# A change to a kernel

A Trainium2 kernel in raw Bass. Each change is traced through the code before it is run; then its result is given, and at the end why.

## The inputs

The reference program's inputs, by name, type and shape:

~~~text
x: float32 [4, 512, 512]
ctx_2048: float32 [4, 512, 512]
mask_1x1xSxS2_fc1: float32 [1, 1, 512, 512]
mask_Bx1xSxS2_ff1: float32 [4, 1, 512, 512]
mask_BxS2_bf1: bool [4, 512]
L0_xattn_ln1_s: float32 [512]
L0_xattn_ln1_b: float32 [512]
L0_xattn_w_qkv: float32 [512, 1536]
L0_xattn_b_qkv: float32 [1536]
L0_xattn_w_ao: float32 [512, 512]
L0_xattn_b_ao: float32 [512]
L0_xattn_ln2_s: float32 [512]
L0_xattn_ln2_b: float32 [512]
L0_xattn_w_q: float32 [512, 512]
L0_xattn_b_q: float32 [512]
L0_xattn_w_kv: float32 [512, 1024]
L0_xattn_b_kv: float32 [1024]
L0_xattn_w_co: float32 [512, 512]
L0_xattn_b_co: float32 [512]
L0_xattn_ln3_s: float32 [512]
L0_xattn_ln3_b: float32 [512]
L0_xattn_w1: float32 [512, 2048]
L0_xattn_b1: float32 [2048]
L0_xattn_w2: float32 [2048, 512]
L0_xattn_b2: float32 [512]
L1_xattn_ln1_w: float32 [512]
L1_xattn_ln1_b: float32 [512]
L1_xattn_q_w: float32 [512, 512]
L1_xattn_q_b: float32 [512]
L1_xattn_k_w: float32 [512, 512]
L1_xattn_k_b: float32 [512]
L1_xattn_v_w: float32 [512, 512]
L1_xattn_v_b: float32 [512]
L1_xattn_cproj_w: float32 [512, 512]
L1_xattn_cproj_b: float32 [512]
L1_xattn_ln2_w: float32 [512]
L1_xattn_ln2_b: float32 [512]
L1_xattn_fc_w: float32 [512, 2048]
L1_xattn_fc_b: float32 [2048]
L1_xattn_proj_w: float32 [2048, 512]
L1_xattn_proj_b: float32 [512]
~~~

## The kernel

This version passes the check below. Parts that the changes do not touch are left out, as marked.

~~~python
import concourse.bass as bass
from concourse import mybir
from contextlib import ExitStack
P = 128
B, S, D = 4, 512, 512
HEADS, HD = 16, 32
HID = 4 * D
KT = D // P
TT = S // P
G = P // HD
NG = HEADS // G
EPS = 1e-5
SCALE = HD ** -0.5
MASKED = 1.7014118346046923e38
QUADS = NG * TT
ITEMS = QUADS * G
UP = HID // 2 // P
SLOTS = 4
RAW = 4
XIN = 6
PROBS = 2 * G
KINDS = ["self", "cross", "mlp", "keys", "mlp"]
UNITS = len(KINDS) * B
OPENS, ENDS = (0, 3 * B), (2 * B - 1, 4 * B - 1)
CHAINS = (range(0, 2 * B), range(3 * B, 4 * B))
SETS = 13
ROLE_ORDER = [[2, 1, 0, 3] if i == 1 else [0, 1, 2, 3] for i in range(SETS)]
HELD = [[0, 1, 2, 3]] * 2 + [[2, 1, 0, 3]] * 6 + [[0, 1, 2, 3]] * 5
EARLY = 5
LOW_ON_DVE = [(0, 0), (0, 1), (0, 3), (7, 2), (7, 3)] + [(i, slot) for i in (1, 2, 8) for slot in (2, 1, 0)] + [(1, 3)] + [(i, slot) for i in (3, 4, 5, 6, 9, 10, 11, 12) for slot in (2, 3)]
TURN_AT = UP + 3
OUT_AT = 6
RING = 3
CTX_AT = {2: -1, 10: 0, 13: 1, 14: 2}
def attends(u):
    return KINDS[u // B] != "mlp"
def splits(job):
    return job[0] in "qk" and KINDS[job[1] // B] == "keys"
def body_of(u):
    return u if u < 2 * B else u - B
def unit_of(body):
    return body if body < 2 * B else body + B
def mlp_of(u):
    return u - 2 * B if u < 3 * B else u - 3 * B
def half_of(u, part):
    return (u + part) % 2
def set_of(u, part=0):
    return [0, 1, 2 + u % B + part, 7, 8 + u % B + part][u // B]
def y_buffer(u):
    kind = KINDS[u // B]
    return (u + 1) % 2 if kind == "self" else u % 2 if kind == "mlp" else 0
def jobs_in(u, s):
    own = [("q", u, 1), ("k", u, 1), ("q", u, 2), ("k", u, 2), ("k", u, 3), ("q", u, 3)]
    if u in OPENS:
        if s < 2:
            return [("v", u, 2 * s), ("v", u, 2 * s + 1)]
        if s < 10:
            return [own[(0, 1, 4, 3, 2, 5)[s - 2]]] if s < 8 else []
    if s < OUT_AT:
        return [own[s]]
    if s < OUT_AT + TT:
        return [("o", u - 1, s - OUT_AT)]
    n = u + 1
    if u in ENDS:
        return [("u", n, s - 10)] if s < 10 + EARLY else []
    return [[("v", n, 0)], [("v", n, 1)], [("v", n, 2)], [("k", n, 0)], [("q", n, 0)], [("v", n, 3)]][s - 10]
def tile_in(u, s):
    n = u + 1
    if attends(n) and KINDS[n // B] != "self":
        return ("e", n, s - 5) if 5 <= s < 9 else ("l", n, s - 9) if 9 <= s < 13 else None
    first = 5 if u in ENDS else 6
    return ("l", n, s - first) if first <= s < first + TT else None
def row_tile_in(u, s):
    tile = tile_in(u, s)
    return tile if tile and tile[0] == "l" else None
def stats_in(u, s):
    n = u + 1
    if attends(n) and KINDS[n // B] != "self":
        return ("l", n, (5, 6, 9, 10).index(s)) if s in (5, 6, 9, 10) else None
    return row_tile_in(u, s + 2)
def highs_in(u, s):
    own = set_of(u)
    if u in OPENS:
        return [(own, 3, s - 2)] if 2 <= s < 2 + KT else []
    if u == B:
        return [(own, 3, s - 14)] if s >= 14 else []
    if u == B + 1:
        return [(own, 3, s + 2)] if s < 2 else []
    if u == B - 1 or u in ENDS:
        n = own + 1
        if 2 <= s < 2 + 3 * KT:
            return [(n, ROLE_ORDER[n][(s - 2) // KT], (s - 2) % KT)]
    return []
class Plan:
    def __init__(self):
        self.t_no, self.a_no, self.d_no, self.split_no = {}, {}, {}, {}
        self.x_no, self.ln_no = {}, {}
        self.bank_of, self.before = {}, {}
        on = [None] * 8
        def entry(key):
            self.t_no[key] = len(self.t_no)
        def tile(key):
            entry(key)
            self.x_no[key] = len(self.x_no)
            if key[0] == "l":
                self.ln_no[key] = len(self.ln_no)
        def job(key, bank):
            numbers = self.d_no if key[0] in "od" else self.a_no
            numbers[key] = len(numbers)
            if splits(key):
                self.split_no[key] = len(self.split_no)
            self.before[key] = on[bank]
            self.bank_of[key] = bank
            on[bank] = key
        def ups(u, first, end):
            for m in range(first, end):
                job(("u", u, m), m % 4)
                if u + 1 < UNITS and 0 <= m - TURN_AT < TT:
                    tile(("l", u + 1, m - TURN_AT))
        def downs(u, part):
            for t in range(TT):
                job(("d", u, part * TT + t), 7 - t % 2)
                if part and u == 3 * B - 1 and t < 2:
                    tile(("e", u + 1, 2 * t))
                    tile(("e", u + 1, 2 * t + 1))
        for t in range(TT):
            tile(("l", 0, t))
        for chain in CHAINS:
            job(("q", chain[0], 0), 0)
            job(("k", chain[0], 0), 1)
            for u in chain:
                for s in range(QUADS):
                    quad = QUADS * body_of(u) + s
                    opening = u in OPENS and s == 0
                    if not opening:
                        entry(("p", G * (quad - 1)))
                        entry(("p", G * (quad - 1) + 1))
                    if not opening:
                        entry(("p", G * (quad - 1) + 2))
                        entry(("p", G * (quad - 1) + 3))
                    if s % TT == 0 and not opening:
                        entry(("r", NG * body_of(u) + s // TT - 1))
                    if tile_in(u, s):
                        tile(tile_in(u, s))
                    for i, key in enumerate(jobs_in(u, s)):
                        job(key, 7 - i)
            u = chain[-1]
            end = QUADS * (body_of(u) + 1)
            for g in range(G):
                entry(("p", G * (end - 1) + g))
            entry(("r", NG * (body_of(u) + 1) - 1))
            ups(u + 1, EARLY, UP)
            for t in range(TT):
                job(("o", u, t), 7 - t % 2)
            for m in range(u + 1, u + 1 + B):
                if m > u + 1:
                    ups(m, 0, UP)
                downs(m, 0)
                ups(m, UP, 2 * UP)
                downs(m, 1)
        self.piece_no, self.low_no = {}, {}
        on_dve = on_pool = 0
        for i, order in enumerate(ROLE_ORDER):
            for slot in order:
                for kt in range(KT):
                    self.piece_no[i, slot, kt] = len(self.piece_no)
                    if (i, slot) in LOW_ON_DVE:
                        self.low_no[i, slot, kt] = ("dve", on_dve)
                        on_dve += 1
                    else:
                        self.low_no[i, slot, kt] = ("pool", on_pool)
                        on_pool += 1
        self.pieces = list(self.piece_no)
        self.bias_no = {}
        for u in range(UNITS):
            for t in range(TT):
                if not attends(u):
                    self.bias_no[u, t] = len(self.bias_no)
        self.mask_no = {(0, t): t for t in range(TT)}
        for u in range(B, 2 * B):
            for t in range(TT):
                self.mask_no[u, t] = len(self.mask_no)
        for u in range(3 * B, 4 * B):
            self.mask_no[u, 0] = len(self.mask_no)
class Unit:
    pass
def xattn_program(nc, ins, out):
    f32, f32r, u8 = mybir.dt.float32, mybir.dt.float32r, mybir.dt.uint8
    ACT = mybir.ActivationFunctionType
    ALU = mybir.AluOpType
    plan = Plan()
    t_no, a_no, d_no, x_no, ln_no, split_no = plan.t_no, plan.a_no, plan.d_no, plan.x_no, plan.ln_no, plan.split_no
    piece_no, low_no, pieces = plan.piece_no, plan.low_no, plan.pieces
    x_in = ins["x"].rearrange("b s d -> (b s) d")
    ctx_in = ins["ctx_2048"].rearrange("b s d -> (b s) d")
    out_rows = out.rearrange("b s d -> (b s) d")
    mask_shared = ins["mask_1x1xSxS2_fc1"].rearrange("a b q k -> (a b q) k")
    mask_batch = ins["mask_Bx1xSxS2_ff1"].rearrange("b a q k -> (b a q) k")
    mask_keys = ins["mask_BxS2_bf1"]
    resid = [nc.dram_tensor(f"resid{i}", (B * S, D), f32, kind="Internal").ap() for i in range(4)]
    L0, L1 = "L0_xattn_", "L1_xattn_"
    def cols(name, c):
        return lambda kt: ins[name][kt * P:(kt + 1) * P, c * D:(c + 1) * D]
    def rows(name, c):
        return lambda kt: ins[name][(c * KT + kt) * P:(c * KT + kt + 1) * P, :]
    def halves(up, down):
        pair = [[cols(up, 2 * h), cols(up, 2 * h + 1), rows(down, 2 * h), rows(down, 2 * h + 1)] for h in range(2)]
        return [pair[i % 2] for i in range(B + 1)]
    weights = [
        [cols(L0 + "w_qkv", 0), cols(L0 + "w_qkv", 1), cols(L0 + "w_qkv", 2), cols(L0 + "w_ao", 0)],
        [cols(L0 + "w_q", 0), cols(L0 + "w_kv", 0), cols(L0 + "w_kv", 1), cols(L0 + "w_co", 0)],
        *halves(L0 + "w1", L0 + "w2"),
        [cols(L1 + "q_w", 0), cols(L1 + "k_w", 0), cols(L1 + "v_w", 0), cols(L1 + "cproj_w", 0)],
        *halves(L1 + "fc_w", L1 + "proj_w"),
    ]
    norms = [("ln1_s", "ln1_b"), ("ln2_s", "ln2_b"), ("ln3_s", "ln3_b")]
    norms = [tuple(L0 + n for n in pair) for pair in norms]
    norms += [(L1 + "ln1_w", L1 + "ln1_b"), (L1 + "ln2_w", L1 + "ln2_b")]
    biases = {0: [(L0 + "b_qkv", 0), (L0 + "b_qkv", 4), (L0 + "b_qkv", 8)],
              1: [(L0 + "b_q", 0), (L0 + "b_kv", 0), (L0 + "b_kv", 4)],
              3: [(L1 + "q_b", 0), (L1 + "k_b", 0), (L1 + "v_b", 0)]}
    hidden_bias = {2: L0 + "b1", 4: L1 + "fc_b"}
    out_bias = [L0 + "b_ao", L0 + "b_co", L0 + "b2", L1 + "cproj_b", L1 + "proj_b"]
    source = [x_in] + resid
    result = resid + [out_rows]
    vec_at, vec_cols, vec_names = {}, 0, []
    for name in (list(norms[0]) + [biases[0][0][0]] + [n for pair in norms for n in pair] + [n for three in biases.values() for n, _ in three]
                 + [n for n in hidden_bias.values()]):
        if name not in vec_at:
            vec_at[name] = vec_cols
            vec_names.append(name)
            vec_cols += ins[name].shape[0] // P
    first_vecs = vec_names[0:3]
    first_cols = vec_at[vec_names[3]]
    ctx = ExitStack()
    with ctx:
        def sb(name, shape, dt=f32):
            return nc.alloc_sbuf_tensor(name, shape, dt)
        def sem(name):
            return ctx.enter_context(nc.semaphore(name))
        arena = (nc.sbuf_base + 31) // 32 * 32
        q32 = sb("q32", [P, NG, S])
        k32 = sb("k32", [P, NG, S])
        mask = sb("mask", [P, TT, S])
        maskadd = sb("maskadd", [P, TT, S])
        hT_hi = nc.alloc_sbuf_tensor_at("hT_hi", [P, UP, S], f32r, offset=arena)
        hT_lo = nc.alloc_sbuf_tensor_at("hT_lo", [P, UP, S], f32r, offset=arena + UP * S * 4)
        parts = [nc.alloc_sbuf_tensor_at(name, [P, RING, S], f32r, offset=arena + i * RING * S * 4)
                 for i, name in enumerate(("q_hi", "k_hi", "q_lo", "k_lo"))]
        qk_hi, qk_lo = parts[0:2], parts[2:4]
        w_hi = sb("w_hi", [P, SLOTS, KT, D], f32r)
        w_lo = sb("w_lo", [P, SLOTS, KT, D], f32r)
        w_raw = sb("w_raw", [P, RAW, D])
        xin = sb("xin", [P, XIN, D])
        yT_hi = [sb("yT_hi", [P, KT, S], f32r), sb("encT_hi", [P, KT, S], f32r)]
        yT_lo = [sb("yT_lo", [P, KT, S], f32r), sb("encT_lo", [P, KT, S], f32r)]
        v_sb = sb("v_sb", [P, 2, TT, D])
        probs = sb("probs", [P, PROBS, S])
        h32 = probs
# ... lines 260 to 270 left out
        stats = sb("stats", [P, XIN, 6])
        moments = sb("moments", [P, XIN, 2])
        rstd = sb("rstd", [P, XIN, 2])
        minus_half = sb("minus_half", [P, 1])
        rowmin = sb("rowmin", [P, ITEMS])
        rowsum = sb("rowsum", [P, ITEMS])
        rinv = sb("rinv", [P, TT * G])
        psum = ctx.enter_context(nc.psum_tensor("psum", [P, 8, S], f32))
        SCORE, TRANS, AV = 0, 4, 6
        const_done = sem("const_done")
        first_loaded = sem("first_loaded")
        vec_loaded = sem("vec_loaded")
        vec_turned = sem("vec_turned")
        vec_done = sem("vec_done")
        w_loaded = [sem(f"w_loaded{i}") for i in range(RAW)]
        qk_loaded = [sem(f"qk_loaded{i}") for i in range(KT)]
        first_hi_done = sem("first_hi_done")
        w_hi_done = sem("w_hi_done")
        w_lo_done = {"pool": sem("w_lo_pool"), "dve": sem("w_lo_dve")}
        bias_loaded = sem("bias_loaded")
        mask_loaded = [sem(f"mask_loaded{i}") for i in range(TT)]
        key_loaded = [sem(f"key_loaded{i}") for i in range(2)]
        mask_done = sem("mask_done")
        x_loaded = [sem(f"x_loaded{i}") for i in range(XIN)]
        ln_stats = sem("ln_stats")
        ln_mom = sem("ln_mom")
        ln_eps = sem("ln_eps")
        ln_rstd = sem("ln_rstd")
        ln_norm = sem("ln_norm")
        x_hi = sem("x_hi")
        x_lo = sem("x_lo")
        a_done = sem("a_done")
        a_free = sem("a_free")
        d_done = sem("d_done")
        d_free = sem("d_free")
        qk_lo_done = sem("qk_lo_done")
        s_done = sem("s_done")
        s_free = sem("s_free")
        rowmin_done = sem("rowmin_done")
        exp_done = sem("exp_done")
        t_done = sem("t_done")
        t_free = sem("t_free")
        av_done = sem("av_done")
        inv_done = sem("inv_done")
        spread_done = sem("spread_done")
        norm_done = sem("norm_done")
        ctx_hi = sem("ctx_hi")
        ctx_lo = sem("ctx_lo")
        early_done = sem("early_done")
        h_hi = sem("h_hi")
        h_lo = sem("h_lo")
        res_loaded = [sem(f"res_loaded{i}") for i in range(TT)]
        res_biased = sem("res_biased")
        body_biased = sem("body_biased")
        stored = [sem(f"stored{i}") for i in range(TT)]
        block = ctx.enter_context(nc.Block())
        def bank(i):
            return psum[:, i, :]
        def ring_at(u, j):
            return (NG * body_of(u) + j) % RING
        def dram_rows(t, u, tt):
            r = (u % B) * S + tt * P
            return t[r:r + P, :]
        def vec(name, c):
            return vecs[:, vec_at[name] + c:vec_at[name] + c + 1]
        def x_slot(key):
            return x_no[key] % XIN
        def staged(key):
            return xin[:, x_slot(key), :].rearrange("p (k q) -> p k q", q=P)
        def activations(key):
            which = y_buffer(key[1]) if key[0] == "l" else 1
            ts = slice(key[2] * P, (key[2] + 1) * P)
            return yT_hi[which][:, :, ts], yT_lo[which][:, :, ts]
        def emptied(key):
            what, u, _ = key
            if what == "e":
                if u == 3 * B:
                    return "u", u - 1, 2 * UP - 1
                return ("k", u - 1, 2 if u - 1 in OPENS else 3) if u > B else ("q", 2, 3)
            if KINDS[u // B] == "self":
                return ("q", u - 2, 3) if u >= 2 else None
            if u == 3 * B:
                return ("u", u - 2, 2 * UP - 1)
            if attends(u):
                return ("q", u - 1, 3)
            if attends(u - 1):
                return ("q", u - 1, 3)
            return ("k", u - 2, 3) if attends(u - 2) else ("u", u - 2, 2 * UP - 1)
        def replaced(i, role):
            u = {1: B - 1, 2: 2 * B - 1, 7: 3 * B - 1, 8: 4 * B - 1}.get(i, 2 * B + i - 3 if i < 7 else 4 * B + i - 9)
            role = HELD[i - 1].index(HELD[i][role])
            if attends(u):
                return [("q", u, 3), ("k", u, 3), ("v", u, 3), ("o", u, 3)][role]
            if i == 7:
                return [("u", u, UP + 3), ("u", u, 2 * UP - 1), ("d", u, 2 * TT - 1), ("d", u, 2 * TT - 1)][role]
            return [("u", u, 3), ("u", u, UP - 1), ("d", u, TT - 1), ("d", u, TT - 1)][role]
        def early(u, m):
            return u - 1 in ENDS and m < EARLY
        def held(i, role):
            return w_hi[:, HELD[i][role]], w_lo[:, HELD[i][role]]
        def wait_job(engine, key):
            if key[0] in "od":
                engine.wait_ge(d_done, d_no[key] + 1)
            else:
                engine.wait_ge(a_done, a_no[key] + 1)
        def wait_low(engine, piece):
            where, n = low_no[piece]
            engine.wait_ge(w_lo_done[where], n + 1)
        def raw_of(piece):
            n = piece_no[piece]
            return probs[:, n, :] if n < 2 * KT else w_raw[:, n % RAW, :]
        def raw_loaded(engine, piece):
            n = piece_no[piece]
            if n < 2 * KT:
                engine.wait_ge(qk_loaded[n // 2], 16)
            else:
                engine.wait_ge(w_loaded[n % RAW], 16 * (n // RAW - 2 * KT // RAW + 1))
        def fetch(engine, piece):
            i, slot, kt = piece
            n = piece_no[piece]
            if n >= 2 * KT + RAW:
                wait_low(engine, pieces[n - RAW])
            engine.dma_start(w_raw[:, n % RAW, :], weights[i][slot](kt)).then_inc(w_loaded[n % RAW], 16)
        def fetch_two(engine, i):
            slot, kt = divmod(2 * i, KT)
            two = ins[L0 + "w_qkv"][kt * P:(kt + 2) * P, slot * D:(slot + 1) * D].rearrange("(k p) d -> p k d", p=P)
            engine.dma_start(probs[:, 2 * i:2 * i + 2, :], two).then_inc(qk_loaded[i], 16)
        def slot_pieces(i, slot):
            return [(i, slot, kt) for kt in range(KT)]
        def next_pieces(u):
            i = set_of(u, 1)
            first, second = slot_pieces(i, 0) + slot_pieces(i, 1), slot_pieces(i, 2) + slot_pieces(i, 3)
            if u != 3 * B - 1:
                return first, second, [], []
            return first, second, slot_pieces(i + 1, 0) + slot_pieces(i + 1, 1), slot_pieces(i + 1, 2)
        @block.sync
        def _(sp):
            def load_tile(key):
                what, u, t = key
                n = x_no[key]
                if n >= XIN:
                    sp.wait_ge(x_lo, n - XIN + 1)
                if what == "e":
                    src = ctx_in
                else:
                    src = source[u // B]
                    if u >= B:
                        sp.wait_ge(stored[t], 16 * (u - B + 1))
                sp.dma_start(xin[:, n % XIN, :], dram_rows(src, u, t)).then_inc(x_loaded[n % XIN], 16)
            def load_res(u, t):
                if u:
                    sp.wait_ge(stored[t], 16 * u)
                sp.dma_start(res[:, t, :], dram_rows(source[u // B], u, t)).then_inc(res_loaded[t], 16)
            def store(what, u, t):
                sp.wait_ge(d_free, d_no[what, u, TT + t if what == "d" else t] + 1)
                sp.dma_start(dram_rows(result[u // B], u, t), res[:, t, :]).then_inc(stored[t], 16)
            def load_out_bias(phase):
                if phase and KINDS[phase - 1] == "mlp":
                    sp.wait_ge(res_biased, B * TT)
                elif phase:
                    sp.wait_ge(body_biased, B * TT * (phase if phase < 3 else 3))
                sp.dma_start(obias[:, :], ins[out_bias[phase]].rearrange("(a n) -> a n", a=1).broadcast_to([P, D]))\
                    .then_inc(bias_loaded, 16)
            def load_mask(u, qt):
                if u:
                    sp.wait_ge(s_free, QUADS * u - TT + qt + 1)
                    sp.wait_ge(mask_done, TT if u == B else plan.mask_no[u - 1, qt] + 1)
                sp.dma_start(mask[:, qt, :], dram_rows(mask_batch if u else mask_shared, u, qt)).then_inc(mask_loaded[qt], 16)
            def load_keys(u):
                if u >= 3 * B + 2:
                    sp.wait_ge(mask_done, plan.mask_no[u - 2, 0] + 1)
                sp.dma_start(mask_u8[:, u % 2, :], mask_keys[u % B:u % B + 1, :].broadcast_to([P, S]))\
                    .then_inc(key_loaded[u % 2], 16)
            def attention_slot(u, s):
                n = u + 1
                kind = KINDS[n // B]
                if u == B and s == 0:
                    load_out_bias(1)
                if kind in ("self", "mlp") and 1 <= s < 5:
                    load_tile(("l", n, s - 1))
                if attends(n) and kind != "self":
                    if 2 <= s < 4:
                        load_tile(("e", n, 2 * s - 4))
                        load_tile(("e", n, 2 * s - 3))
                    if 3 <= s < 5:
                        load_tile(("l", n, s - 3))
                    if 7 <= s < 9:
                        load_tile(("l", n, s - 5))
                if u not in OPENS and OUT_AT < s <= OUT_AT + TT:
                    store("o", u - 1, s - OUT_AT - 1)
                if s == 11:
                    for t in range(TT):
                        load_res(u, t)
                if KINDS[u // B] == "cross" and s == 0:
                    load_mask(u, TT - 1)
                if kind == "cross" and 13 <= s:
                    load_mask(n, s - 13)
                if kind == "keys" and s == 9:
                    load_keys(n)
                for piece in highs_in(u, s + 1) if s + 1 < QUADS else [] if u in ENDS else highs_in(u + 1, 0):
                    fetch(sp, piece)
                if u in ENDS and s == QUADS - 1:
                    for piece in slot_pieces(set_of(n), 3):
                        fetch(sp, piece)
            def turn_over(u):
                load_out_bias(u // B + 1)
                for t in range(TT):
                    store("o", u, t)
                    load_res(u + 1, t)
            def mlp_unit(u):
                first, second, late, later = next_pieces(u)
                if u - 1 not in ENDS:
                    for t in range(TT):
                        load_res(u, t)
                if u - 1 in ENDS:
                    sp.wait_ge(h_hi, 2 * UP * mlp_of(u) + EARLY)
                if u + 1 < UNITS:
                    for t in range(TT):
                        load_tile(("l", u + 1, t))
                if u == 3 * B - 1:
                    load_keys(u + 1)
                    load_tile(("e", u + 1, 0))
                    load_tile(("e", u + 1, 1))
                for piece in first + second + late[0:RAW]:
                    fetch(sp, piece)
                if u == 3 * B - 1:
                    load_out_bias(3)
                    load_tile(("e", u + 1, 2))
                    load_tile(("e", u + 1, 3))
                rest = late[RAW:] + later
                for t in range(TT):
                    store("d", u, t)
                    for piece in rest[2 * t:2 * t + 2]:
                        fetch(sp, piece)
            for t in range(TT):
                load_tile(("l", 0, t))
            for i in range(KT):
                fetch_two(sp, i)
            load_mask(0, 0)
            for piece in slot_pieces(0, 2):
                fetch(sp, piece)
            for name in vec_names[3:]:
                n = ins[name].shape[0] // P
                sp.dma_start(vec_rows[vec_at[name]:vec_at[name] + n, :], ins[name].rearrange("(t p) -> t p", p=P))\
                    .then_inc(vec_loaded, 16)
            for qt in range(1, TT):
                load_mask(0, qt)
            load_out_bias(0)
            for chain in CHAINS:
                for u in chain:
                    for s in range(QUADS):
                        attention_slot(u, s)
                turn_over(chain[-1])
                for u in range(chain[-1] + 1, chain[-1] + 1 + B):
                    mlp_unit(u)
            for t in range(TT):
                sp.wait_ge(stored[t], 16 * UNITS)
        @block.gpsimd
        def _(pool):
            nc.gpsimd.memset(ident[:, :], 0.0).then_inc(const_done, 1)
            nc.gpsimd.memset(minus_half[:, :], -0.5).then_inc(const_done, 1)
            pool.wait_ge(const_done, 2)
            nc.gpsimd.affine_select(out=ident[:, :], in_=ident[:, :], compare_op=ALU.not_equal, fill=1.0, base=0,
                                    pattern=[[-1, P]], channel_multiplier=1).then_inc(const_done, 1)
            def weight_low(piece):
                i, slot, kt = piece
                n = piece_no[piece]
                pool.wait_ge(w_hi_done, n - KT + 1)
                nc.gpsimd.tensor_tensor(w_lo[:, HELD[i][slot], kt, :], raw_of(piece), w_hi[:, HELD[i][slot], kt, :].bitcast(f32),
                                        ALU.subtract).then_inc(w_lo_done["pool"], 1)
            def first_high(kt):
                raw_loaded(pool, (0, 0, kt))
                nc.gpsimd.tensor_copy(w_hi[:, 0, kt, :], raw_of((0, 0, kt))).then_inc(first_hi_done, 1)
            def inverse_deviation(key):
                n, i = ln_no[key] + 1, x_slot(key)
                pool.wait_ge(ln_mom, n)
                nc.gpsimd.tensor_scalar(rstd[:, i, 0:1], moments[:, i, 1:2], EPS, None, ALU.add).then_inc(ln_eps, 1)
                pool.wait_ge(ln_eps, n)
                nc.gpsimd.tensor_tensor(rstd[:, i, 1:2], rstd[:, i, 0:1], minus_half[:, 0:1], ALU.pow).then_inc(ln_rstd, 1)
            def normalise_tile(key):
                n, i = ln_no[key] + 1, x_slot(key)
                inverse_deviation(key)
                pool.wait_ge(ln_rstd, n)
                nc.gpsimd.tensor_scalar(xin[:, i, :], xin[:, i, :], moments[:, i, 0:1], rstd[:, i, 1:2],
                                        ALU.subtract, ALU.mult).then_inc(ln_norm, 1)
            def tile_high(key):
                pool.wait_ge(t_free, t_no[key] + 1)
                before = emptied(key)
                if before:
                    wait_job(pool, before)
                nc.gpsimd.tensor_copy(activations(key)[0], staged(key)).then_inc(x_hi, 1)
            def spread(group):
                pool.wait_ge(inv_done, group + 1)
                if group:
                    pool.wait_ge(t_done, t_no["r", group - 1] + 1)
                nc.gpsimd.tensor_copy(rspread[:, :].rearrange("p (n d) -> p n d", d=HD),
                                      rinv[:, :].unsqueeze(2).broadcast_to([P, TT * G, HD])).then_inc(spread_done, 1)
            def bias_res(u, t):
                if (u % B, t) == (0, 0):
                    pool.wait_ge(bias_loaded, 16 * (u // B + 1))
                pool.wait_ge(res_loaded[t], 16 * (u + 1))
                nc.gpsimd.tensor_tensor(res[:, t, :], res[:, t, :], obias[:, :], ALU.add).then_inc(res_biased, 1)
            def mask_part(u, qt):
                pool.wait_ge(mask_loaded[qt], 16 * (u - B + 2 if u else 1))
                if u:
                    pool.wait_ge(rowmin_done, G * (QUADS * u - TT + qt + 1))
                nc.gpsimd.tensor_scalar(maskadd[:, qt, :], mask[:, qt, :], 1.0, -10000.0, ALU.subtract, ALU.mult)\
                    .then_inc(mask_done, 1)
            def keys_part(u):
                pool.wait_ge(key_loaded[u % 2], 16 * ((u - 3 * B) // 2 + 1))
                if u == 3 * B:
                    pool.wait_ge(d_done, d_no["d", u - 1, 2 * TT - 1] + 1)
                elif u >= 3 * B + 2:
                    pool.wait_ge(rowmin_done, ITEMS * body_of(u - 1))
                nc.gpsimd.tensor_scalar(maskadd[:, u % 2, :], mask_u8[:, u % 2, :], 1.0, MASKED, ALU.subtract, ALU.mult)\
                    .then_inc(mask_done, 1)
            def attention_slot(u, s):
                n = u + 1
                if tile_in(u, s - 1):
                    tile_high(tile_in(u, s - 1))
                if row_tile_in(u, s + 1):
                    normalise_tile(row_tile_in(u, s + 1))
                if s % TT == 0 and not (u in OPENS and s == 0):
                    spread(NG * body_of(u) + s // TT - 1)
                if KINDS[n // B] == "cross" and s >= 14:
                    mask_part(n, s - 14)
                if KINDS[u // B] == "cross" and s < 2:
                    mask_part(u, s + 2)
                if KINDS[n // B] == "keys" and s == 11:
                    keys_part(n)
            def turn_over(u):
                n = u + 1
                spread(NG * (body_of(u) + 1) - 1)
                for piece in slot_pieces(set_of(n), 3):
                    weight_low(piece)
                for t in range(TT):
                    bias_res(n, t)
            def mlp_unit(u):
                first, _, late, _ = next_pieces(u)
                if u - 1 not in ENDS:
                    for t in range(TT):
                        bias_res(u, t)
                for piece in first:
                    weight_low(piece)
                if u + 1 < UNITS:
                    for t in range(TT):
                        normalise_tile(("l", u + 1, t))
                    for t in range(TT):
                        tile_high(("l", u + 1, t))
                for i, piece in enumerate(late):
                    weight_low(piece)
                    if i in (2, 5):
                        tile_high(("e", u + 1, 2 * (i // 3)))
                        tile_high(("e", u + 1, 2 * (i // 3) + 1))
                if u == 3 * B - 1:
                    keys_part(u + 1)
            for t in range(TT):
                inverse_deviation(("l", 0, t))
            for t in range(TT):
                first_high(t)
                tile_high(("l", 0, t))
            mask_part(0, 0)
            for piece in slot_pieces(0, 2):
                weight_low(piece)
            for qt in range(1, TT):
                mask_part(0, qt)
            for chain in CHAINS:
                for u in chain:
# ... lines 639 to 644 left out
        def _(pe):
            mm = nc.tensor.matmul
            def three(dst, lhs, rhs, first, last):
                mm(dst, lhs[0], rhs[0], start=first, stop=False)
                mm(dst, lhs[0], rhs[1], start=False, stop=False)
                return mm(dst, lhs[1], rhs[0], start=False, stop=last)
            def bank_clear(key):
                before = plan.before[key]
                if before is None:
                    return
                if before[0] in "od":
                    pe.wait_ge(d_free, d_no[before] + 1)
                elif splits(before):
                    pe.wait_ge(qk_lo_done, split_no[before] + 1)
                else:
                    pe.wait_ge(a_free, a_no[before] + 1)
            def weights_ready(i, slot):
                wait_low(pe, (i, slot, KT - 1))
            def qk_part(key, kt):
                what, u, j = key
                which = 0 if what == "q" else 1
                tiles, buffer = ("l", y_buffer(u)) if which == 0 or KINDS[u // B] == "self" else ("e", 1)
                if kt == 0:
                    bank_clear(key)
# ... lines 669 to 676 left out
            def v_part(key, kt):
                _, u, t = key
                tiles, buffer = ("l", y_buffer(u)) if KINDS[u // B] == "self" else ("e", 1)
                if kt == 0:
                    bank_clear(key)
# ... lines 682 to 689 left out
            def out_part(key, kt):
                _, u, t = key
                if kt == 0:
                    bank_clear(key)
                    weights_ready(set_of(u), 3)
                    pe.wait_ge(ctx_lo, NG * (body_of(u) + 1))
                ts = slice(t * P, (t + 1) * P)
                end = three(bank(plan.bank_of[key]), (ctxT_hi[:, kt, ts], ctxT_lo[:, kt, ts]),
                            (w_hi[:, 3, kt, :], w_lo[:, 3, kt, :]), kt == 0, kt == KT - 1)
                if kt == KT - 1:
                    end.then_inc(d_done, 1)
# ... lines 701 to 716 left out
            def up_job(u, m):
                for kt in range(KT):
                    up_part(("u", u, m), kt)
# ... lines 720 to 732 left out
            def t_bank(e):
                if e >= 2:
                    pe.wait_ge(t_free, e - 1)
                return psum[:, TRANS + e % 2, :]
            def tile_turn(key):
                if key[0] == "l":
                    pe.wait_ge(ln_norm, ln_no[key] + 1)
                else:
                    pe.wait_ge(x_loaded[x_slot(key)], 16 * (x_no[key] // XIN + 1))
                dst = t_bank(t_no[key])
                for ft in range(KT):
                    end = nc.tensor.transpose(dst[:, ft * P:(ft + 1) * P], xin[:, x_slot(key), ft * P:(ft + 1) * P],
                                              ident[:, :])
                end.then_inc(t_done, 1)
            def item_turn(n):
                pe.wait_ge(exp_done, n + 1)
                dst = t_bank(t_no["p", n])
                for kt in range(KT):
                    end = nc.tensor.transpose(dst[:, kt * P:(kt + 1) * P], probs[:, n % PROBS, kt * P:(kt + 1) * P],
                                              ident[:, :])
                end.then_inc(t_done, 1)
            def reciprocal_turn(group):
                pe.wait_ge(spread_done, group + 1)
                dst = t_bank(t_no["r", group])
                for qt in range(TT):
                    end = nc.tensor.transpose(dst[:, qt * P:(qt + 1) * P], rspread[:, qt * P:(qt + 1) * P], ident[:, :])
                end.then_inc(t_done, 1)
            def scores(u, s):
                j, qt = divmod(s, TT)
                quad = QUADS * body_of(u) + s
                keys = KINDS[u // B] == "keys"
                if qt == 0 and keys:
                    pe.wait_ge(qk_lo_done, max(split_no["q", u, j], split_no["k", u, j]) + 1)
                elif qt == 0:
                    pe.wait_ge(a_free, max(a_no["q", u, j], a_no["k", u, j]) + 1)
                if quad:
# ... lines 769 to 802 left out
            def linear(u, s, quarter):
                jobs = jobs_in(u, s)
                for i in range(quarter * len(jobs), (quarter + 1) * len(jobs)):
                    key, kt = jobs[i // KT], i % KT
                    if key[0] == "o":
                        out_part(key, kt)
                    elif key[0] == "v":
                        v_part(key, kt)
                    elif key[0] == "u":
                        up_part(key, kt)
                    else:
                        qk_part(key, kt)
            def attention_slot(u, s):
                quad = QUADS * body_of(u) + s
                opening = u in OPENS and s == 0
                scores(u, s)
                if u == 0 and s == 0:
                    pe.wait_ge(vec_done, 2)
                if not (u in OPENS and s < 2):
                    values(quad - 2)
                for g in range(G):
# ... lines 824 to 830 left out
            def turn_over(u):
                end = QUADS * (body_of(u) + 1)
                n = u + 1
                values(end - 2)
                if KINDS[u // B] == "keys":
                    pe.wait_ge(rowmin_done, G * end)
                else:
# ... lines 838 to 887 left out
        def _(dve):
            def tile_stats(key):
                n, i = ln_no[key] + 1, x_slot(key)
                dve.wait_ge(x_loaded[i], 16 * (x_no[key] // XIN + 1))
                nc.vector.bn_stats(stats[:, i, :], xin[:, i, :]).then_inc(ln_stats, 1)
                dve.wait_ge(ln_stats, n)
                nc.vector.bn_aggr(moments[:, i, :], stats[:, i, :]).then_inc(ln_mom, 1)
            def tile_low(key):
                dve.wait_ge(x_hi, x_no[key] + 1)
                high, low = activations(key)
                nc.vector.tensor_tensor(low, staged(key), high.bitcast(f32), ALU.subtract).then_inc(x_lo, 1)
            def weight_low(piece):
                i, slot, kt = piece
                n = piece_no[piece]
                if n < KT:
                    dve.wait_ge(first_hi_done, n + 1)
                else:
                    dve.wait_ge(w_hi_done, n - KT + 1)
                nc.vector.tensor_tensor(w_lo[:, HELD[i][slot], kt, :], raw_of(piece), w_hi[:, HELD[i][slot], kt, :].bitcast(f32),
                                        ALU.subtract).then_inc(w_lo_done["dve"], 1)
            def add_residual(key):
                what, u, i = key
                t = i % TT
                dve.wait_ge(d_done, d_no[key] + 1)
                if attends(u):
                    dve.wait_ge(body_biased, TT * body_of(u) + t + 1)
                elif i < TT:
                    dve.wait_ge(res_biased, plan.bias_no[u, t] + 1)
                else:
                    dve.wait_ge(d_free, d_no[what, u, t] + 1)
                nc.vector.tensor_tensor(res[:, t, :], bank(plan.bank_of[key]), res[:, t, :], ALU.add).then_inc(d_free, 1)
            def add_bias(u, t):
                if (u % B, t) == (0, 0):
                    dve.wait_ge(bias_loaded, 16 * (u // B + 1))
                dve.wait_ge(res_loaded[t], 16 * (u + 1))
                nc.vector.tensor_tensor(res[:, t, :], res[:, t, :], obias[:, :], ALU.add).then_inc(body_biased, 1)
            def mask_scores(u, s):
                quad = QUADS * body_of(u) + s
                dve.wait_ge(s_done, G * (quad + 1))
                if not (u in OPENS and s < 2):
                    dve.wait_ge(t_done, t_no["p", G * (quad - 1) - 1] + 1)
                if s < TT and (u == 0 or u >= B):
                    dve.wait_ge(mask_done, plan.mask_no[u, s] + 1)
                half = G * (quad % 2)
                nc.vector.scalar_tensor_tensor(out=probs[:, half:half + G, :], in0=psum[:, SCORE:SCORE + G, :],
                                               scalar=-SCALE,
                                               in1=mask[:, s % TT, :].unsqueeze(1).broadcast_to([P, G, S]),
                                               op0=ALU.mult, op1=ALU.mult).then_inc(s_free, 1)
            def row_minimum(u, s, g):
                quad = QUADS * body_of(u) + s
                n = G * quad + g
                c = n % ITEMS
                if KINDS[u // B] == "keys":
                    if g == 0:
                        dve.wait_ge(s_done, G * (quad + 1))
                        if not (u in OPENS and s < 2):
                            dve.wait_ge(t_done, t_no["p", G * (quad - 1) - 1] + 1)
                        if s == 0:
# ... lines 946 to 955 left out
            def invert(group):
                dve.wait_ge(exp_done, TT * G * (group + 1))
                if group:
                    dve.wait_ge(spread_done, group)
                c = group % NG * TT * G
                nc.vector.reciprocal(rinv[:, :], rowsum[:, c:c + TT * G]).then_inc(inv_done, 1)
            def normalise(group):
                dve.wait_ge(t_free, t_no["r", group] + 1)
                dve.wait_ge(av_done, TT * G * (group + 1))
                nc.vector.tensor_tensor(ctx32[:, group % 2, :], bank(AV), ctx32[:, group % 2, :], ALU.mult).then_inc(norm_done, 1)
            def context_low(group):
                body, j = divmod(group, NG)
                name, c = biases[unit_of(body) // B][2]
                dve.wait_ge(ctx_hi, group + 1)
                nc.vector.scalar_tensor_tensor(out=ctxT_lo[:, j, :], in0=ctx32[:, group % 2, :], scalar=vec(name, c + j),
                                               in1=ctxT_hi[:, j, :].bitcast(f32), op0=ALU.add, op1=ALU.subtract)\
                    .then_inc(ctx_lo, 1)
            def hidden_low(u, m):
                n = 2 * UP * mlp_of(u) + m
                dve.wait_ge(h_hi, n + 1)
                nc.vector.tensor_tensor(hT_lo[:, m % UP, :], h32[:, m % PROBS, :], hT_hi[:, m % UP, :].bitcast(f32),
                                        ALU.subtract)\
                    .then_inc(h_lo, 1)
            def split_low(key):
                what, u, j = key
                which = 0 if what == "q" else 1
                name, c = biases[u // B][which]
                at = ring_at(u, j)
                dve.wait_ge(a_free, a_no[key] + 1)
                nc.vector.scalar_tensor_tensor(out=qk_lo[which][:, at, :], in0=bank(plan.bank_of[key]),
                                               scalar=vec(name, c + j), in1=qk_hi[which][:, at, :].bitcast(f32),
                                               op0=ALU.add, op1=ALU.subtract).then_inc(qk_lo_done, 1)
            def attention_slot(u, s):
                opens = u in OPENS
                base = NG * body_of(u)
                if not opens and OUT_AT < s <= OUT_AT + TT:
                    add_residual(("o", u - 1, s - OUT_AT - 1))
                for key in jobs_in(u, s - 1) if s else [] if opens else jobs_in(u - 1, QUADS - 1):
                    if splits(key):
                        split_low(key)
                if KINDS[u // B] != "keys":
                    mask_scores(u, s)
                if s % TT == 0 and not (opens and s == 0):
                    invert(base + s // TT - 1)
                row_minimum(u, s, 0)
                if tile_in(u, s - 1):
                    tile_low(tile_in(u, s - 1))
                if s in CTX_AT and not (opens and s == 2):
                    context_low(base + CTX_AT[s])
                if s % TT == 1 and not (opens and s == 1):
                    normalise(base + s // TT - 1)
# ... lines 1007 to 1060 left out
            def normalise_first(t):
                dve.wait_ge(ln_rstd, t + 1)
                nc.vector.tensor_scalar(xin[:, t, :], xin[:, t, :], moments[:, t, 0:1], rstd[:, t, 1:2],
                                        ALU.subtract, ALU.mult).then_inc(ln_norm, 1)
# ... lines 1065 to 1086 left out
        def _(act):
            def stage(key):
                act.wait_ge(t_done, t_no[key] + 1)
                src = psum[:, TRANS + t_no[key] % 2, :].rearrange("p (k q) -> p k q", q=P)
                if key[0] == "e":
                    nc.scalar.activation(staged(key), src, ACT.Copy).then_inc(t_free, 1)
                    return
                scale, shift = norms[key[1] // B]
                for ft in range(KT):
                    end = nc.scalar.activation(staged(key)[:, ft, :], src[:, ft, :], ACT.Identity,
                                               bias=vec(shift, ft), scale=vec(scale, ft))
                end.then_inc(t_free, 1)
            def evict(key):
                what, u, i = key
                act.wait_ge(a_done, a_no[key] + 1)
                src = bank(plan.bank_of[key])
                if what == "u":
                    act.wait_ge(x_lo, x_no["l", u, TT - 1] + 1)
                    nc.scalar.activation(xin[:, i, :], src, ACT.Copy).then_inc(a_free, 1)
                    return
                body = body_of(u)
                if what == "v":
                    if body >= 2:
                        act.wait_ge(av_done, ITEMS * (body - 1))
                    nc.scalar.activation(v_sb[:, body % 2, i, :], src, ACT.Copy).then_inc(a_free, 1)
                    return
                if splits(key):
                    if u not in OPENS or i >= RING:
                        act.wait_ge(s_done, G * TT * (NG * body + i - RING + 1))
                    which = 0 if what == "q" else 1
                    name, c = biases[u // B][which]
                    nc.scalar.activation(qk_hi[which][:, ring_at(u, i), :], src, ACT.Identity, bias=vec(name, c + i))\
                        .then_inc(a_free, 1)
                    return
                if u not in OPENS:
                    act.wait_ge(s_done, G * (QUADS * (body - 1) + TT * (i + 1)))
                name, c = biases[u // B][0 if what == "q" else 1]
                nc.scalar.activation((q32 if what == "q" else k32)[:, i, :], src, ACT.Identity, bias=vec(name, c + i))\
                    .then_inc(a_free, 1)
            def copy_item(n):
                e = t_no["p", n]
                act.wait_ge(t_done, e + 1)
                if n >= G:
                    act.wait_ge(av_done, n // G * G)
                nc.scalar.activation(pT[:, n % G, :, :].rearrange("p k q -> p (k q)"), psum[:, TRANS + e % 2, :], ACT.Copy)\
                    .then_inc(t_free, 1)
            def exponent(n):
                c = n % ITEMS
                act.wait_ge(rowmin_done, n + 1)
                nc.scalar.activation(probs[:, n % PROBS, :], probs[:, n % PROBS, :], ACT.Exp, bias=rowmin[:, c:c + 1],
                                     scale=-1.0, accum_out=rowsum[:, c:c + 1]).then_inc(exp_done, 1)
            def copy_reciprocals(group):
                e = t_no["r", group]
                act.wait_ge(t_done, e + 1)
                if group >= 2:
                    act.wait_ge(ctx_lo, group - 1)
                nc.scalar.activation(ctx32[:, group % 2, :], psum[:, TRANS + e % 2, :], ACT.Copy).then_inc(t_free, 1)
            def context_high(group):
                body, j = divmod(group, NG)
                name, c = biases[unit_of(body) // B][2]
                act.wait_ge(norm_done, group + 1)
                if j == 0 and unit_of(body) not in OPENS:
                    act.wait_ge(d_done, d_no["o", unit_of(body) - 1, TT - 1] + 1)
                nc.scalar.activation(ctxT_hi[:, j, :], ctx32[:, group % 2, :], ACT.Identity, bias=vec(name, c + j)).then_inc(ctx_hi, 1)
            def weight_high(piece):
                i, slot, kt = piece
                n = piece_no[piece]
                if i and kt == 0:
                    wait_job(act, replaced(i, slot))
                raw_loaded(act, piece)
                nc.scalar.activation(w_hi[:, HELD[i][slot], kt, :], raw_of(piece), ACT.Copy).then_inc(w_hi_done, 1)
# ... lines 1158 to 1171 left out
            def hidden_high(u, m):
                if early(u, m):
                    act.wait_ge(early_done, EARLY * (u // B // 4) + m + 1)
                else:
                    act.wait_ge(a_free, a_no["u", u, m] + 1)
                if m == UP:
                    act.wait_ge(d_done, d_no["d", u, TT - 1] + 1)
                if m == 0 and u - 1 not in ENDS:
                    act.wait_ge(d_done, d_no["d", u - 1, 2 * TT - 1] + 1)
                nc.scalar.activation(hT_hi[:, m % UP, :], h32[:, m % PROBS, :], ACT.Copy).then_inc(h_hi, 1)
            def attention_slot(u, s):
                quad = QUADS * body_of(u) + s
                opening = u in OPENS and s == 0
                base = NG * body_of(u)
                if not opening:
# ... lines 1187 to 1190 left out
                    exponent(G * quad - 1)
                if s in CTX_AT and not (u in OPENS and s == 2):
                    context_high(base + CTX_AT[s])
                for piece in highs_in(u, s):
                    weight_high(piece)
# ... lines 1196 to 1286 left out
_INS = ['x', 'ctx_2048', 'mask_1x1xSxS2_fc1', 'mask_Bx1xSxS2_ff1', 'mask_BxS2_bf1',
# ... lines 1288 to 1293 left out
def kernel(**inputs):
# ... lines 1295 to 1300 left out
    for name in _INS:
        a = _np.ascontiguousarray(inputs[name])
        arrays[f"in_{name}"] = a
        aps[name] = nc.dram_tensor(f"in_{name}", a.shape, _mybir.dt.from_np(a.dtype), kind="ExternalInput").ap()
    out = nc.dram_tensor("out_0", (B, S, D), _mybir.dt.float32, kind="ExternalOutput").ap()
# ... lines 1306 to 1309 left out
~~~

## The check

Each version is built for the chip and then run in the instruction-level simulator with its race detector on. The run must end, and the outputs must be finite and agree with the reference within bounds. A version can fail by a data race, a semaphore race, a deadlock, NaN or inf, wrong values, a read of memory that it has not written, or a refusal by the build. The simulator fills memory that was never written with NaN and refuses most reads of bytes that still belong to an earlier tile.

## Change 1, to the kernel above

~~~diff
--- before.py
+++ after.py
@@ -24,14 +24,14 @@
 OPENS, ENDS = (0, 3 * B), (2 * B - 1, 4 * B - 1)
 CHAINS = (range(0, 2 * B), range(3 * B, 4 * B))
 SETS = 13
-ROLE_ORDER = [[2, 1, 0, 3] if i == 1 else [0, 1, 2, 3] for i in range(SETS)]
+ROLE_ORDER = [[2, 0, 1, 3] if i == 1 else [0, 1, 2, 3] for i in range(SETS)]
 HELD = [[0, 1, 2, 3]] * 2 + [[2, 1, 0, 3]] * 6 + [[0, 1, 2, 3]] * 5
 EARLY = 5
 LOW_ON_DVE = [(0, 0), (0, 1), (0, 3), (7, 2), (7, 3)] + [(i, slot) for i in (1, 2, 8) for slot in (2, 1, 0)] + [(1, 3)] + [(i, slot) for i in (3, 4, 5, 6, 9, 10, 11, 12) for slot in (2, 3)]
 TURN_AT = UP + 3
 OUT_AT = 6
 RING = 3
-CTX_AT = {2: -1, 10: 0, 13: 1, 14: 2}
+CTX_AT = {2: -1, 10: 0, 14: 1, 15: 2}
 def attends(u):
     return KINDS[u // B] != "mlp"
 def splits(job):
@@ -49,6 +49,8 @@
 def y_buffer(u):
     kind = KINDS[u // B]
     return (u + 1) % 2 if kind == "self" else u % 2 if kind == "mlp" else 0
+def rows_first(u):
+    return u not in OPENS and attends(u + 1) and KINDS[(u + 1) // B] != "self"
 def jobs_in(u, s):
     own = [("q", u, 1), ("k", u, 1), ("q", u, 2), ("k", u, 2), ("k", u, 3), ("q", u, 3)]
     if u in OPENS:
@@ -63,9 +65,13 @@
     n = u + 1
     if u in ENDS:
         return [("u", n, s - 10)] if s < 10 + EARLY else []
-    return [[("v", n, 0)], [("v", n, 1)], [("v", n, 2)], [("k", n, 0)], [("q", n, 0)], [("v", n, 3)]][s - 10]
+    ahead = [("v", n, 0), ("v", n, 1), ("v", n, 2), ("k", n, 0), ("q", n, 0), ("v", n, 3)]
+    return [ahead[(0, 1, 4, 2, 3, 5)[s - 10] if rows_first(u) else s - 10]]
 def tile_in(u, s):
     n = u + 1
+    if rows_first(u):
+        what, t = ("l", "l", "e", "e")[(s - 5) % 4], (s - 5) % 2 + 2 * ((s - 5) // 4)
+        return (what, n, t) if 5 <= s < 13 else None
     if attends(n) and KINDS[n // B] != "self":
         return ("e", n, s - 5) if 5 <= s < 9 else ("l", n, s - 9) if 9 <= s < 13 else None
     first = 5 if u in ENDS else 6
@@ -75,6 +81,8 @@
     return tile if tile and tile[0] == "l" else None
 def stats_in(u, s):
     n = u + 1
+    if rows_first(u):
+        return ("l", n, s - 3) if 3 <= s < 3 + TT else None
     if attends(n) and KINDS[n // B] != "self":
         return ("l", n, (5, 6, 9, 10).index(s)) if s in (5, 6, 9, 10) else None
     return row_tile_in(u, s + 2)
@@ -448,7 +456,16 @@
                     load_out_bias(1)
                 if kind in ("self", "mlp") and 1 <= s < 5:
                     load_tile(("l", n, s - 1))
-                if attends(n) and kind != "self":
+                if rows_first(u):
+                    if s in (0, 3):
+                        load_tile(("l", n, 2 * (s // 3)))
+                        load_tile(("l", n, 2 * (s // 3) + 1))
+                    if s == 2:
+                        load_tile(("e", n, 0))
+                        load_tile(("e", n, 1))
+                    if 7 <= s < 9:
+                        load_tile(("e", n, s - 5))
+                elif attends(n) and kind != "self":
                     if 2 <= s < 4:
                         load_tile(("e", n, 2 * s - 4))
                         load_tile(("e", n, 2 * s - 3))
~~~

### Trace

1. Hunks in order.
 - Header: `ROLE_ORDER[1]` goes from `[2, 1, 0, 3]` to `[2, 0, 1, 3]`. This renumbers `piece_no` and `low_no` of set 1, the raw slots, and the `w_hi_done` and `w_lo_done` counts.
 - `CTX_AT` moves contexts 1 and 2 from slots 13/14 to 14/15 (`ctx32`, `ctxT_hi`, `ctxT_lo`).
 - `rows_first(u)` is new.
 - `jobs_in`: for such u the jobs ahead become v0, v1, q0, v2, k0, v3, on bank 7.
 - `tile_in`: l0 l1 e0 e1 l2 l3 e2 e3 at slots 5 to 12 (`x_no`, `t_no`, xin slots, yT/encT).
 - `stats_in`: l0..l3 at slots 3 to 6.
 - sync: loads of l0,l1 at slot 0, e0,e1 at 2, l2,l3 at 3, e2 at 7 and e3 at 8.

2. Which units change? B=4, OPENS=(0,12). The next unit must be cross (4..7) or keys (12..15), and u itself not opening. In the attention chains that gives u = 3, 4, 5, 6, 13, 14. Unit 12 keeps the old schedule, and 7 and 15 are followed by mlp. Each changed unit still makes 8 tiles, so later `x_no` values and slots keep their values.

3. Are the tiles loaded in the order in which they are numbered? Let N be the first x_no. `tile_in` gives s=5: index 0, l0; s=6: l1; s=7: 2%4, e0; s=8: e1; s=9: l, 0+2 = l2; s=10: l3; s=11: e2; s=12: e3. The loads run l0, l1 (N, N+1), e0, e1 (N+2, N+3), l2, l3 (N+4, N+5), then `load_tile(("e", n, s - 5))` at 7 and 8, which is e2, e3 (N+6, N+7). They match one to one.

4. Can a load overwrite a live xin slot, or wait for ever? `sp.wait_ge(x_lo, n - XIN + 1)`: l3 asks for x_lo >= N, the whole preceding unit, whose last tile is made low at slot 13. e2 asks for N+1, which is l0 low in DVE slot 6. e3 asks for N+2, which is l1 low in DVE slot 7. Both are needed by PE only at slots 11 and 12. The fetches behind them on sync serve ACT slots 8 and 9, and neither DVE slot 6 nor 7 needs those. The chain x_lo, sync, `x_loaded`, reader orders every byte of xin, and also moments and stats, which are indexed by the same slot.

5. Are the source rows in DRAM stored? l of n waits `stored[t]` >= 16*(n-B+1). At n=4 this is unit 0, stored in unit 1. At n=7, issued in slot 0 of unit 6, it is unit 3, stored in unit 4 slots 7 to 10. At n=14 and 15 these are units 10 and 11, of an earlier phase. These waits are met.

6. Unit 4 slot 0 puts `load_out_bias(1)` ahead of l0, l1. It waits for `body_biased` 16. The bias calls of `add_bias` are in omitted lines. Unit 3's residual rows are loaded by `if s == 11`, and unit 4's first residual add asks for its count at slot 7. Printed lines place no bias after stats at slot 3, but do not fix the slot either.

7. Layer norm. DVE does stats l0 at 3, l1 at 4, l2 at 5, l3 at 6, in `ln_no` order. Pool runs `normalise_tile(row_tile_in(u, s + 1))`: l0 at slot 4, l1 at 5, l2 at 8, l3 at 9. PE turns them at 5, 6, 9, 10 after `ln_norm`. Each producer comes at least one slot ahead, and `ln_mom` counts 1, 2, 3, 4 in that order.

8. Does `tile_high` overwrite activations still being read? l0 is written by Pool in slot 6 into buffer 0. `emptied` returns ("q", n-1, 3), the job of slot 5, which is `own[5]`. For n=4 buffer 0 belongs to unit 3 (y_buffer (3+1)%2=0), whose q, k and v all end with q3, so the wait covers it. e0 in slot 8 waits for ("k", n-1, 3), job of slot 4, or ("q",2,3) for n=4, where unit 2 used buffer 1. TensorE matmuls complete in program order, as the TensorE page of the Trainium skill states, so one a_done count covers earlier readers too. No overlap remains.

9. Can a job run ahead of its tiles? v0 at 10 uses e0, ready in slot 8; v1 at 11 uses e1, ready 9. q0 at 12 uses all l; l3 is turned at 10 and low at 11. v2 at 13 uses e2, low at 12. k0 at 14 uses e3, low at 13. v3 at 15. The x_lo wait inside `v_part` is in omitted lines: a wait on the unit's last tile would stop v0 at slot 10 against e3 turned at 12. The printed lines do not show that, and v(t) itself reads only rows of tile t.

10. Set 1 weights. In unit 3, highs run role 2 at slots 2..5, role 0 at 6..9, role 1 at 10..13. ACT slot 6 now waits for `replaced(1, 0)` = ("q",3,3), PE slot 5. Could that close a loop? PE slot 5 needs bank 7 free of k3 from slot 4, and items of quad 4, whose last exponent opens ACT slot 5. The eviction slot is omitted in ACT, but `jobs_in(u, s - 1)` in DVE points to the following slot. No need for work after ACT slot 6 appears. Role 1 waits for k3 of slot 4, long past.

11. Readiness: q0 at slot 12 needs highs of 6..9; k0 at 14 needs highs of 10..13, the distance q0 had before. All set 1 lows are in `LOW_ON_DVE`, and `fetch`, `raw_of` and `weights_ready` take their numbers from `piece_no`/`low_no`, built from the same ROLE_ORDER. Raw slots n%4 hold kt as before.

12. q0 before k0 in a_no and split_no. `before` on bank 7 follows `jobs_in`, as do `linear` and DVE's `split_low`. For n=14, q0's eviction waits `s_done` G*TT*(NG*body-2), i.e. group 1 of unit 13, done at slot 7; q0 comes at 12. For q32 it asks for scores of group 0 of u, done at slot 3. `scores` takes the max of both numbers, so the swap is harmless.

13. CTX_AT. ctx32 halves: groups base+1 and base+3 share one. `copy_reciprocals(base+3)` comes in the next slot 0 with `ctx_lo` >= base+2, meaning group base+1, now low at slot 14. Group base+4 at the next slot 4 needs group base+2, low at 15. Group base+2 at slot 12 needs group 0, low at 10, unchanged. `normalise` fills base+1 at 9 and base+2 at 13, both ahead of 14 and 15. The out projection waits `ctx_lo` for all four groups. Openings skip only s==2.

14. Keys and masks: `load_mask(u, TT-1)` at slot 0 waits s_free 16u, slot 15 of the preceding unit, so the slot 2 loads behind it are not held by later work. New operands use existing instructions only.

15. Weighing: every printed wait is met with matching counts. The riskiest new access is the early overwrite of buffer 0 by l0 in slot 6, closed by `return ("q", u - 1, 3)`. What remains is a possible cycle in the omitted `v_part` wait or bias slot; nothing printed supports one. The forecast is a pass.

Verdict before the run: it passes the check (chance of passing: 82 in 100).

### Result

The version passed the check. It also gave the right result on a Trainium2 chip.

## Why change 1 passed

A near version deadlocked:

~~~text
DeadlockException: Deadlock detected!
simulate(): machine quiescent with 5 timeline(s) still parked — deadlock:
  Core 0: PE waits for DVE, DVE waits for PE.
  Core 0: PE is stuck at I-6324 (EventSemaphore, just before kernel.py:650): w_lo_dve (Sem116) is 23 and must be >= 24. DVE I-20028 (TensorTensor, kernel.py:908) would add 1, but comes 13 instructions after I-20015, where DVE is stuck; 100 more instructions would add to it.
[cut]
~~~

From that version to this one (the hunks that bear on the fault; 4 others are left out):

~~~diff
--- before.py
+++ after.py
@@ -25,5 +25,5 @@
 CHAINS = (range(0, 2 * B), range(3 * B, 4 * B))
 SETS = 13
-ROLE_ORDER = [[2, 1, 0, 3] if i == 1 else [0, 1, 2, 3] for i in range(SETS)]
+ROLE_ORDER = [[2, 0, 1, 3] if i == 1 else [0, 1, 2, 3] for i in range(SETS)]
 HELD = [[0, 1, 2, 3]] * 2 + [[2, 1, 0, 3]] * 6 + [[0, 1, 2, 3]] * 5
 EARLY = 5
@@ -64,10 +66,13 @@
     if u in ENDS:
         return [("u", n, s - 10)] if s < 10 + EARLY else []
-    return [[("v", n, 0)], [("v", n, 1)], [("q", n, 0)], [("v", n, 2)], [("k", n, 0)], [("v", n, 3)]][s - 10]
+    ahead = [("v", n, 0), ("v", n, 1), ("v", n, 2), ("k", n, 0), ("q", n, 0), ("v", n, 3)]
+    return [ahead[(0, 1, 4, 2, 3, 5)[s - 10] if rows_first(u) else s - 10]]
 def tile_in(u, s):
     n = u + 1
-    if attends(n) and KINDS[n // B] != "self":
+    if rows_first(u):
         what, t = ("l", "l", "e", "e")[(s - 5) % 4], (s - 5) % 2 + 2 * ((s - 5) // 4)
         return (what, n, t) if 5 <= s < 13 else None
+    if attends(n) and KINDS[n // B] != "self":
+        return ("e", n, s - 5) if 5 <= s < 9 else ("l", n, s - 9) if 9 <= s < 13 else None
     first = 5 if u in ENDS else 6
     return ("l", n, s - first) if first <= s < first + TT else None
~~~

The deciding place is q0 of unit 4, which `jobs_in(3, 12)` now issues two slots earlier. PE waits there for the low part of its last weight piece, (1, 0, 3). The changed `ROLE_ORDER` keeps this safe. In `highs_in` for u = 3, role 2 is made in slots 2 to 5, role 0 in 6 to 9 and role 1 in 10 to 13. So q0 at slot 12 and k0 at slot 14 both find their highs in earlier slots.

The near version had q0 at slot 12 but `[2, 1, 0, 3]`, which put role 0's highs in slots 10 to 13. Set 0 gives DVE 12 lows, and roles 2, 1, 0 of set 1 follow as 12 to 23. `wait_low` for (1, 0, 3) therefore asks for 24, exactly the message's "is 23 and must be >= 24".

That high is coded in ACT slot 13, after the PE slot that needs it. The message says DVE is stuck 13 instructions before the subtraction and waits for PE. Which wait holds it is not printed; likely it is for later PE work. The deciding rule, that a job may not precede its weights' slot, comes from the code's in-order queues and waits. With the new order, q0's threshold is 20.

The trace in hindsight. Step 11 decided it: "q0 at slot 12 needs highs of 6..9; k0 at 14 needs highs of 10..13". It did not count the thresholds, which are 20 and 24.

Step 4 is false for one unit: "whose last tile is made low at slot 13". For u = 3 the preceding unit 2 turns its tiles in slots 6 to 9, so the last low is in slot 10. The conclusion stands. Step 1 also errs in listing "the raw slots" among what is renumbered: each role has four pieces, so a set 1 piece keeps raw slot kt, as step 11 says.

Steps 6, 9 and 10 leaned on left-out lines: the slot of `add_bias`, the x_lo wait in `v_part` and ACT's eviction slot. The pass shows that none of them closes a cycle in this version. Step 15 ranked the buffer 0 overwrite as riskiest, while the near run broke at the weight order that step 11 had closed.

To carry over. When a job is moved to an earlier slot, list the slot in which the last piece of its weights is made, and check that the production order moved with it, by computing the semaphore threshold from the numbering.
